# Split load of the first adjacency slice, and an on-chip indexed gather for part of the diagonal edge rows

A Trainium2 kernel in raw Bass, reviewed for correctness before it was run.

## The reference

~~~python
import numpy as np
import jax
import jax.numpy as jnp
def _softmax(x, axis=-1):
    return jax.nn.softmax(x, axis=axis)
def _gelu(x):
    return jax.nn.gelu(x, approximate=True)
def _silu(x):
    return jax.nn.silu(x)
def _sigmoid(x):
    return jax.nn.sigmoid(x)
def _layernorm(x, axis=-1, eps=1e-05):
    m = jnp.mean(x, axis=axis, keepdims=True)
    v = jnp.var(x, axis=axis, keepdims=True)
    return (x - m) / jnp.sqrt(v + eps)
def _scatter_add(tgt, idx, src, axis=0):
    return tgt.at[idx].add(src)
def _segment_sum(src, seg, n):
    return jax.ops.segment_sum(src, seg, n)
kernel_name = 'mk_adj_resnorm_d2_adj_r2_1e5351'
def setup_inputs(seed: int=0):
    np.random.seed(seed)
    _w = jnp.asarray
    def _rec_inputs():
        import jax
        import jax.numpy as jnp
        _gk = jax.random.key(seed)
        x = -0.003407 + 1.001 * jax.random.normal(jax.random.fold_in(_gk, 1), (512, 128), jnp.float32)
        _a = jax.random.bernoulli(jax.random.fold_in(_gk, 2), 0.03125, (512, 512))
        _a = jnp.logical_or(_a, jnp.swapaxes(_a, -1, -2))
        _a = jnp.logical_or(_a, jnp.eye(512, dtype=bool))
        adj = _a.astype(jnp.int32)
        return (x, adj)
    x, adj = _rec_inputs()
    def _L0_gnn_setup():
        import jax, jax.numpy as jnp
        import numpy as np
        N = 512
        H = 128
        key = jax.random.key(seed)
        k1, k2, k3, k4, k5, k6, k7 = jax.random.split(key, 7)
        s = 1.0 / np.sqrt(H)
        node_features = jax.random.normal(k1, (N, H), dtype=jnp.float32)
        adjacency_matrix = jax.random.randint(k2, (N, N), 0, 2, dtype=jnp.int32)
        edge_table = jax.random.normal(k3, (N * N, H), dtype=jnp.float32)
        w_ih = jax.random.uniform(k4, (3 * H, H), minval=-s, maxval=s, dtype=jnp.float32)
        w_hh = jax.random.uniform(k5, (3 * H, H), minval=-s, maxval=s, dtype=jnp.float32)
        b_ih = jax.random.uniform(k6, (3 * H,), minval=-s, maxval=s, dtype=jnp.float32)
        b_hh = jax.random.uniform(k7, (3 * H,), minval=-s, maxval=s, dtype=jnp.float32)
        return {'node_features': node_features, 'adjacency_matrix': adjacency_matrix, 'edge_table': edge_table, 'w_ih': w_ih, 'w_hh': w_hh, 'b_ih': b_ih, 'b_hh': b_hh}
    _L0_gnn_all = _L0_gnn_setup()
    _L0_gnn_in = {k: v for k, v in _L0_gnn_all.items() if k in ('edge_table', 'w_ih', 'w_hh', 'b_ih', 'b_hh')}
    del _L0_gnn_all
    def _L1_gnn_setup():
        import jax, jax.numpy as jnp
        import numpy as np
        N = 6144
        IN_DIM = 128
        OUT_DIM = 128
        LR_SLOPE = 0.01
        NEG_INF = -9e+16
        key = jax.random.key(seed)
        k1, k2, k3, k4 = jax.random.split(key, 4)
        emb_mat = jax.random.normal(k1, (N, IN_DIM), dtype=jnp.float32)
        adj_mat = jax.random.randint(k2, (N, N), 0, 2, dtype=jnp.int32)
        W = jax.random.normal(k3, (OUT_DIM, IN_DIM), dtype=jnp.float32) * (2.0 / (IN_DIM + OUT_DIM)) ** 0.5
        a = jax.random.normal(k4, (2 * OUT_DIM, 1), dtype=jnp.float32) * (2.0 / (2 * OUT_DIM + 1)) ** 0.5
        return {'emb_mat': emb_mat, 'adj_mat': adj_mat, 'W': W, 'a': a}
    _L1_gnn_all = _L1_gnn_setup()
    _L1_gnn_in = {k: v for k, v in _L1_gnn_all.items() if k in ('W', 'a')}
    del _L1_gnn_all
    return {'x': x, 'adj': adj, 'L0_gnn_edge_table': _L0_gnn_in['edge_table'], 'L0_gnn_w_ih': _L0_gnn_in['w_ih'], 'L0_gnn_w_hh': _L0_gnn_in['w_hh'], 'L0_gnn_b_ih': _L0_gnn_in['b_ih'], 'L0_gnn_b_hh': _L0_gnn_in['b_hh'], 'L1_gnn_W': _L1_gnn_in['W'], 'L1_gnn_a': _L1_gnn_in['a']}
def reference(x, adj, L0_gnn_edge_table, L0_gnn_w_ih, L0_gnn_w_hh, L0_gnn_b_ih, L0_gnn_b_hh, L1_gnn_W, L1_gnn_a):
    import jax
    import jax.numpy as jnp
    def _L0_gnn_ref(node_features, adjacency_matrix, edge_table, w_ih, w_hh, b_ih, b_hh):
        import jax, jax.numpy as jnp
        import numpy as np
        N = 512
        H = 128
        n, h = node_features.shape
        T = edge_table.reshape(n, n, h)
        adj = adjacency_matrix.astype(node_features.dtype)
        agg = jnp.einsum('ij,jh,ijh->ih', adj, node_features, T)
        gi = agg @ w_ih.T + b_ih
        gh = node_features @ w_hh.T + b_hh
        ir, iz, in_ = jnp.split(gi, 3, axis=-1)
        hr, hz, hn = jnp.split(gh, 3, axis=-1)
        r = jax.nn.sigmoid(ir + hr)
        z = jax.nn.sigmoid(iz + hz)
        nn_ = jnp.tanh(in_ + r * hn)
        return (1.0 - z) * nn_ + z * node_features
    def _L1_gnn_ref(emb_mat, adj_mat, W, a):
        import jax, jax.numpy as jnp
        import numpy as np
        N = 6144
        IN_DIM = 128
        OUT_DIM = 128
        LR_SLOPE = 0.01
        NEG_INF = -9e+16
        out_dim = W.shape[0]
        e_new = emb_mat @ W.T
        a1 = a[:out_dim, :]
        a2 = a[out_dim:, :]
        source_scores = e_new @ a1
        target_scores = e_new @ a2
        e = source_scores + target_scores.T
        e = jax.nn.leaky_relu(e, negative_slope=LR_SLOPE)
        e = jnp.where(adj_mat > 0, e, NEG_INF)
        attention = jax.nn.softmax(e, axis=-1)
        e_transf = attention @ e_new
        return jax.nn.relu(e_transf)
    x = _layernorm(x + _L0_gnn_ref(x, adj, L0_gnn_edge_table, L0_gnn_w_ih, L0_gnn_w_hh, L0_gnn_b_ih, L0_gnn_b_hh), axis=-1)
    x = _layernorm(x + _L1_gnn_ref(x, adj, L1_gnn_W, L1_gnn_a), axis=-1)
    return x
_drawn_inputs = setup_inputs
def setup_inputs(seed=0):
    import zlib
    import numpy as np
    out = dict(_drawn_inputs(seed))
    spreads = {}
    factors = {'L0_gnn_b_ih': 4.982, 'L0_gnn_b_hh': 6.916}
    for name, (base, spread) in spreads.items():
        noise = np.random.default_rng([zlib.crc32(name.encode()), seed]).standard_normal(out[name].shape)
        drawn = base * np.exp(spread * noise) if base else spread * noise
        out[name] = jnp.asarray(drawn.astype(out[name].dtype))
    for name, factor in factors.items():
        out[name] = (out[name] * factor).astype(out[name].dtype)
    return out
~~~

## The kernel before

This version passed the check below.

Parts that the change does not touch are left out, as marked.

~~~python
from contextlib import ExitStack
import concourse.bass as bass
from concourse import mybir
F32 = mybir.dt.float32
BF16 = mybir.dt.bfloat16
F16 = mybir.dt.float16
I32 = mybir.dt.int32
U32 = mybir.dt.uint32
ALU = mybir.AluOpType
ACT = mybir.ActivationFunctionType
P = 128
TOP = 8
SPLIT = 2
CAP_A = 8
FACTS = 2
HALVES = 2
DENSE = 128
BLOCK = 2
QUAD = 4
STRIP = 32
BATCH = 4
SINGLES = 3
SORTED_TILES = ((0, 32, 6), (32, 32, 4), (64, 64, 7), (128, 128, 10), (256, 128, 7), (384, 128, 4))
ROW_BUFFERS = 8
HOT_BUFFERS = 4
DENSE_BUFFERS = 10
EPS = 1e-5
MASKED = -9e16
LEAST = -3e38
QUAD_PACE = 13, 10
ORDER_STEP = 1
PERM_STEP = 3
SORT_STEPS = (3, 5, 8, 10, 12, 14)
B_ROUND_STEPS = (4, 5, 6, 7, 8, 9, 10, 11, 12, 13, 15)
SORT_X_STEPS = (6, 7)
FACTS_STEP = 8
OWN_STEP = 5
CENTRE_STEP = 4
BOUND_STEPS = (10, 11, 13, 15)
RING_BYTES = 2048
OPEN_STEPS = (18, 26)
WARM = (19, 4)
def resgnn_kernel(nc, x, xT, adj, adjT, own, own_T, T, w_ihT, w_hhT, b_ihT, b_hhT, W, WT, aT, out):
    N, H = x.shape
    TILES = N // P
    SPARSE = N - DENSE
    PART = SPARSE // SPLIT
    PARTS = TILES * SPLIT
    BLOCKS = DENSE // BLOCK
    QUADS = DENSE // QUAD
    GROUPS = QUADS // QUAD
    QUAD_BLOCKS = QUAD // BLOCK
    PART_BATCHES = CAP_A // BATCH
    assert H == P and GROUPS * QUAD * QUAD == DENSE and T.shape[0] == N * N
    S_TILES = len(SORTED_TILES)
    COPIES = [P // ranks for _, ranks, _ in SORTED_TILES]
    SLOTS = [slots for _, _, slots in SORTED_TILES]
    TAKEN = [COPIES[u] * SLOTS[u] for u in range(S_TILES)]
    ROUNDS = [-(-TAKEN[u] // TOP) for u in range(S_TILES)]
# ... lines 60 to 62 left out
    B_BATCHES = [(u, SLOT_0[u] + k, min(BATCH, SLOTS[u] - k)) for u in range(S_TILES - 1)
                 for k in range(0, SLOTS[u], BATCH)]
    B_BATCHES += [(S_TILES - 1, SLOT_0[-1], SLOTS[-1] - SINGLES)]
    B_BATCHES += [(S_TILES - 1, SLOT_0[-1] + k, 1) for k in range(SLOTS[-1] - SINGLES, SLOTS[-1])]
    assert 0 < SLOTS[-1] - SINGLES <= BATCH
    A_ALL = PARTS * PART_BATCHES
    ALL = A_ALL + len(B_BATCHES)
    QUAD_STEPS = [min(g for g in range(ALL) if g * QUAD_PACE[0] // QUAD_PACE[1] > m) for m in range(QUADS)]
    def size(g):
        return BATCH if g < A_ALL else B_BATCHES[g - A_ALL][2]
    def arrived(g):
        return sum(16 * size(b) for b in range(g % ROW_BUFFERS, g + 1, ROW_BUFFERS))
    with ExitStack() as ctx:
        def sb(name, shape, dt=F32):
            return ctx.enter_context(nc.sbuf_tensor(name, shape, dt))
        def sem(name):
            return ctx.enter_context(nc.semaphore(name))
        def bank(name):
            return ctx.enter_context(nc.psum_tensor(name, [P, 512], F32))
        ident = sb("ident", [P, P])
        ones = sb("ones", [P, P])
        zeros = sb("zeros", [P, 512], BF16)
        node_key = sb("node_key", [P, N])
        taken = sb("taken", [P, S_TILES])
        slot_key = sb("slot_key", [P, S_TILES * P])
        own_at = sb("own_at", [P, TILES])
        own_key = sb("own_key", [P, TILES, SPARSE])
        adj_own = sb("adj_own", [P, TILES], I32)
        own_f = sb("own_f", [P, TILES])
        own_row = sb("own_row", [P, TILES, H])
        row_off = sb("row_off", [P, TILES])
        neg_half = sb("neg_half", [P, TILES])
        x_facts = sb("x_facts", [P, TILES, H + FACTS])
        adj_j = sb("adj_j", [P, TILES, N], I32)
        adj_i = sb("adj_i", [P, TILES, N], I32)
        x_t = sb("x_t", [P, N])
        w_ih = sb("w_ih", [P, 3 * H])
        w_hh = sb("w_hh", [P, 3 * H])
        b_ih = sb("b_ih", [P, 3])
        b_hh = sb("b_hh", [P, 3])
        w_att = sb("w_att", [P, H])
        w_ext = sb("w_ext", [P, H + 2])
        centre = sb("centre", [P, P])
        a_att = sb("a_att", [P, 2])
        t_dense = sb("t_dense", [P, DENSE_BUFFERS, BLOCK, TILES * H])
        adj_d = sb("adj_d", [P, TILES, DENSE, QUAD])
        dense_out = sb("dense_out", [P, 2, H])
        key = sb("key", [P, PARTS, PART])
        key_h = sb("key_h", [P, TILES, SPARSE], F16)
        perm_h = sb("perm_h", [P, TILES, S_TILES * P], F16)
        top = sb("top", [P, PARTS, TOP])
        idx = sb("idx", [P, PARTS, CAP_A], U32)
# ... lines 115 to 134 left out
        most = sb("most", [P, 1])
        left = sb("left", [P, 1], I32)
        c_key = sb("c_key", [P, 1])
        c_row = t_dense[:, 0, 0, :].rearrange("p (c h) -> p c h", h=H)
# ... lines 139 to 165 left out
        top_score = sb("top_score", [P, TILES])
        neg_top = sb("neg_top", [P, TILES])
        prob = t_dense[:, 0:2, :, :].rearrange("p a b n -> p (a b) n")
        prob_sum = sb("prob_sum", [P, TILES])
        prob_t = t_dense[:, 2:4, :, :].rearrange("p a b (c i) -> p (a b) c i", i=P)
        x1_scaled = sb("x1_scaled", [P, TILES, H])
        eps_scaled = sb("eps_scaled", [P, TILES])
        y2 = t_dense[:, 4, 0, :].rearrange("p (t h) -> p t h", h=H)
        out_sb = t_dense[:, 4, 1, :].rearrange("p (t h) -> p t h", h=H)
        ps_agg, ps_key, ps_x, ps_sx, ps_a, ps_b, ps_r, ps_z = (
            bank(f"ps_{n}") for n in ("agg", "key", "x", "sx", "a", "b", "r", "z"))
        SORTED_BANKS = (ps_sx, ps_b)
        DENSE_BANKS = (ps_r, ps_z)
        R_BANKS = (ps_r, ps_a)
        Z_BANKS = (ps_z, ps_x)
        N_BANKS = (ps_sx, ps_b)
        Y_PLACES = ((ps_agg, 0), (ps_agg, 1), (ps_r, 0), (ps_r, 1))
        E_BANKS = (ps_key, ps_z)
        ps_t = ps_sx
        PROB_BANKS = (ps_b, ps_a, ps_x, ps_z)
        OUT_BANKS = (ps_agg, ps_r, ps_key, ps_sx)
        adj_in = [sem(f"adj_in{c}") for c in range(TILES)]
        x_in, adj_i_in, gru_in, att_in = (sem(n) for n in ("x_in", "adj_i_in", "gru_in", "att_in"))
        key_made, consts_ready, ident_zero, taken_ready = (
            sem(n) for n in ("key_made", "consts_ready", "ident_zero", "taken_ready"))
        own_key_ready, slots_ready, own_in, own_f_ready, own_made = (
            sem(n) for n in ("own_key_ready", "slots_ready", "own_in", "own_f_ready", "own_made"))
        key_in_psum, x_in_psum = sem("key_in_psum"), sem("x_in_psum")
        key_ready, top_ready, idx_ready = (sem(n) for n in ("key_ready", "top_ready", "idx_ready"))
        gathered = [sem(f"gathered{b}") for b in range(ROW_BUFFERS)]
        hot_apart, hot_made, made, added = (sem(n) for n in ("hot_apart", "hot_made", "made", "added"))
        dense_in = [sem(f"dense_in{b}") for b in range(DENSE_BUFFERS)]
        adj_d_zero, adj_d_ready, dense_made, dense_done, dense_copied, dense_folded = (
            sem(n) for n in ("adj_d_zero", "adj_d_ready", "dense_made", "dense_done", "dense_copied", "dense_folded"))
        counted, odd_ready, leaves_ready, order_ready, neg_order_ready = (
            sem(n) for n in ("counted", "odd_ready", "leaves_ready", "order_ready", "neg_order_ready"))
        diag_ready, order_spread, ranked, rank_key_ready, perm_ready = (
            sem(n) for n in ("diag_ready", "order_spread", "ranked", "rank_key_ready", "perm_ready"))
        facts_ready, x_sorted, key_h_ready, perm_h_ready, key_sorted = (
            sem(n) for n in ("facts_ready", "x_sorted", "key_h_ready", "perm_h_ready", "key_sorted"))
        s_facts_ready, spare_ready, most_ready, left_ready = (
            sem(n) for n in ("s_facts_ready", "spare_ready", "most_ready", "left_ready"))
        replaced, s_top_ready, s_sel_ready, s_row_ready = (
            sem(n) for n in ("replaced", "s_top_ready", "s_sel_ready", "s_row_ready"))
        c_adj_ready, c_turn, c_in, c_made, c_left = (
            sem(n) for n in ("c_adj_ready", "c_turn", "c_in", "c_made", "c_left"))
        bias_sum, bias_ready, hn_done, hn_ready, agg_done, agg_copied, gates_done = (
            sem(n) for n in ("bias_sum", "bias_ready", "hn_done", "hn_ready", "agg_done", "agg_copied", "gates_done"))
        tanh_r, tanh_z, r_hn, n_sum, n_ready, x_part_ready, one_z_ready, n_part_ready = (
            sem(n) for n in ("tanh_r", "tanh_z", "r_hn", "n_sum", "n_ready", "x_part_ready", "one_z_ready",
                             "n_part_ready"))
        y_turned, stats_ready, moments_ready, var_ready, rstd_ready, shift2_ready = (
            sem(n) for n in ("y_turned", "stats_ready", "moments_ready", "var_ready", "rstd_ready", "shift2_ready"))
        x1_ready = sem("x1_ready")
        att_done, att_ready, centre_ready, centred, w_ext_ready, bound_ready = (
            sem(n) for n in ("att_done", "att_ready", "centre_ready", "centred", "w_ext_ready", "bound_ready"))
        e_done, e_ready, target_diag_ready, target_done, score_ready, leaky_ready, top_score_ready, neg_top_ready = (
            sem(n) for n in ("e_done", "e_ready", "target_diag_ready", "target_done", "score_ready", "leaky_ready",
                             "top_score_ready", "neg_top_ready"))
        prob_ready, prob_turned, prob_t_ready, prob_t_by_dve, mixed, scaled = (
            sem(n) for n in ("prob_ready", "prob_turned", "prob_t_ready", "prob_t_by_dve", "mixed", "scaled"))
        y2_ready, stats2_ready, moments2_ready, var2_ready, rstd2_ready, out_ready, last_out_ready, stored = (
            sem(n) for n in ("y2_ready", "stats2_ready", "moments2_ready", "var2_ready", "rstd2_ready",
                             "out_ready", "last_out_ready", "stored"))
        CONSTS = 4
        def sorted_x(t, n=H, to=0):
            return SORTED_BANKS[t // 3][:, (t % 3) * (H + FACTS) + to:(t % 3) * (H + FACTS) + to + n]
        def half_of(h):
            return slice(h * (N // 2), (h + 1) * (N // 2))
        def extended(t, first, n):
            at = t % 2 * (H + 2) + first
            return E_BANKS[t // 2][:, at:at + n]
        def y_rows(t):
            bank, place = Y_PLACES[t]
            return bank[:, place * P:(place + 1) * P]
        block = ctx.enter_context(nc.Block())
        @block.sync
        def _(sp):
            adjT_v = adjT.rearrange("(p c) i -> p c i", c=TILES)
            T_v = T.rearrange("(i p c) h -> p i (c h)", p=P, c=TILES)
            def load_dense(k):
                if k >= DENSE_BUFFERS:
                    sp.wait_ge(dense_done, k - DENSE_BUFFERS + 1)
                i = SPARSE + k * BLOCK
                sp.dma_start(t_dense[:, k % DENSE_BUFFERS, :, :], T_v[:, i:i + BLOCK, :]).then_inc(
                    dense_in[k % DENSE_BUFFERS], 16)
            for c in range(TILES):
                sp.dma_start(adj_j[:, c, :], adjT_v[:, c, :]).then_inc(adj_in[c], 16)
                if c == 0:
                    sp.dma_start(x_facts[:, :, 0:H], x.rearrange("(p c) h -> p c h", c=TILES)).then_inc(x_in, 16)
            for k in range(2 * QUAD_BLOCKS):
                load_dense(k)
            for to, of in ((x_t, xT), (w_ih, w_ihT), (w_hh, w_hhT), (b_ih, b_ihT), (b_hh, b_hhT)):
                sp.dma_start(to[:, :], of).then_inc(gru_in, 16)
            for k in range(2 * QUAD_BLOCKS, 4 * QUAD_BLOCKS):
                load_dense(k)
            for to, of in ((w_att[:, :], W), (w_ext[:, 0:H], WT), (a_att[:, :], aT)):
                sp.dma_start(to, of).then_inc(att_in, 16)
            sp.dma_start(adj_own[:, :], own).then_inc(own_in, 16)
            sp.dma_start(own_row[:, :, :], own_T.rearrange("(p c) h -> p c h", c=TILES)).then_inc(own_in, 16)
            for k in range(4 * QUAD_BLOCKS, 8 * QUAD_BLOCKS):
                load_dense(k)
            sp.dma_start(adj_i[:, :, :], adj.rearrange("(c p) j -> p c j", p=P)).then_inc(adj_i_in, 16)
            for k in range(8 * QUAD_BLOCKS, BLOCKS):
                load_dense(k)
            sp.wait_ge(left_ready, 1)
            some_left = sp.value_load(left[0:1, 0:1], min_val=0, max_val=1)
            sp.wait_ge(dense_done, BLOCKS)
            with sp.If(some_left > 0):
                with sp.Fori(0, N, 1) as i:
                    sp.wait_ge(c_turn, i + 1)
                    sp.dma_start(t_dense[:, 0, 0:1, :], T_v[:, bass.ds(i, 1), :]).then_inc(c_in, 16)
            out_v = out.rearrange("(c p) h -> c p h", p=P)
            for t in range(TILES):
                if t < TILES - 1:
                    sp.wait_ge(out_ready, t + 1)
                else:
                    sp.wait_ge(last_out_ready, 1)
                sp.dma_start(out_v[t], out_sb[:, t, :]).then_inc(stored, 16)
            sp.wait_ge(stored, 16 * TILES)
        @block.gpsimd
        def _(pool):
            pool.iota(node_key[:, :], [[-1, N]], base=SPARSE, channel_multiplier=0,
                      allow_small_or_imprecise_dtypes=True).then_inc(key_made, 1)
            pool.iota(row_off[:, :], [[1, TILES]], base=N * SPARSE, channel_multiplier=TILES,
                      allow_small_or_imprecise_dtypes=True).then_inc(key_made, 1)
            pool.iota(own_at[:, :], [[-1, TILES]], base=SPARSE, channel_multiplier=-TILES,
                      allow_small_or_imprecise_dtypes=True).then_inc(key_made, 1)
            pool.memset(ident[:, :], 0.0).then_inc(ident_zero, 1)
            pool.memset(ones[:, :], 1.0).then_inc(consts_ready, 1)
            pool.memset(zeros[:, :], 0.0).then_inc(consts_ready, 1)
            pool.memset(neg_half[:, :], -0.5).then_inc(consts_ready, 1)
            pool.wait_ge(ident_zero, 1)
            pool.affine_select(out=ident[:, :], in_=ident[:, :], compare_op=ALU.not_equal, fill=1.0, base=0,
                               pattern=[[-1, P]], channel_multiplier=1).then_inc(consts_ready, 1)
            pool.wait_ge(consts_ready, CONSTS)
            def gather(to, at):
                return pool.indirect_dma_start(to, None, T, bass.IndirectOffsetOnAxis(ap=at, axis=0))
            def gather_batch(g, at):
                if g >= ROW_BUFFERS:
                    pool.wait_ge(added, g - ROW_BUFFERS + 1)
                for k in range(size(g)):
                    gather(rows[:, g % ROW_BUFFERS, k, :], at(k)).then_inc(gathered[g % ROW_BUFFERS], 16)
            for part in range(PARTS):
                pool.wait_ge(idx_ready, part + 1)
                for q in range(PART_BATCHES):
                    gather_batch(part * PART_BATCHES + q,
                                 lambda k: idx[:, part, q * BATCH + k:q * BATCH + k + 1])
            for j, (u, first, n) in enumerate(B_BATCHES):
                pool.wait_ge(s_row_ready, u + 1)
                gather_batch(A_ALL + j, lambda k: s_row[:, first + k:first + k + 1])
            pool.drain()
            for h in range(HALVES):
                half = half_of(h)
                pool.wait_ge(tanh_z, h + 1)
                pool.tensor_scalar(one_z[:, half], th_z[:, half], -1.0, 1.0, ALU.mult, ALU.add).then_inc(one_z_ready, 1)
            for u in range(2):
                pair = slice(2 * u, 2 * u + 2)
                pool.wait_ge(var_ready, u + 1)
                pool.tensor_tensor(rstd[:, pair], var_eps[:, pair], neg_half[:, pair], ALU.pow).then_inc(rstd_ready, 1)
            def scale_by_sum(t):
                pool.wait_ge(prob_ready, t + 1)
                pool.wait_ge(x1_ready, t + 1)
                pool.tensor_scalar(x1_scaled[:, t, :], x1[:, t, :], prob_sum[:, t:t + 1], None, ALU.mult).then_inc(
                    scaled, 1)
                pool.tensor_scalar(eps_scaled[:, t:t + 1], prob_sum[:, t:t + 1], prob_sum[:, t:t + 1], EPS,
                                   ALU.mult, ALU.mult).then_inc(scaled, 1)
            for t in range(TILES):
                scale_by_sum(t)
            for t in range(TILES):
                pool.wait_ge(var2_ready, t + 1)
                pool.tensor_tensor(rstd2[:, t:t + 1], var_eps2[:, t:t + 1], neg_half[:, 0:1], ALU.pow).then_inc(
                    rstd2_ready, 1)
                if t < TILES - 1:
                    pool.wait_ge(rstd2_ready, t + 1)
                    pool.tensor_scalar(shift2[:, t:t + 1], moments2[:, t, 0:1], rstd2[:, t:t + 1], -1.0,
                                       ALU.mult, ALU.mult).then_inc(shift2_ready, 1)
        @block.vector
        def _(dve):
            def times_key(to, adjacency, keys):
                return dve.scalar_tensor_tensor(out=to, in0=adjacency, scalar=1.0, in1=keys,
                                                op0=ALU.is_equal, op1=ALU.mult)
            def row_index(to, of, offset):
                return dve.tensor_scalar(to, of, -float(N), offset, ALU.mult, ALU.add)
            def leave_own(c):
                dve.scalar_tensor_tensor(out=own_key[:, c, :], in0=node_key[:, 0:SPARSE], scalar=own_at[:, c:c + 1],
                                         in1=node_key[:, 0:SPARSE], op0=ALU.not_equal,
                                         op1=ALU.mult).then_inc(own_key_ready, 1)
            def times_own():
                dve.wait_ge(own_in, 32)
                dve.tensor_copy(own_f[:, :], adj_own[:, :]).then_inc(own_f_ready, 1)
                dve.wait_ge(own_f_ready, 1)
                for c in range(TILES):
                    dve.scalar_tensor_tensor(out=own_row[:, c, :], in0=own_row[:, c, :], scalar=own_f[:, c:c + 1],
                                             in1=x_facts[:, c, 0:H], op0=ALU.mult, op1=ALU.mult).then_inc(own_made, 1)
            def find_a(part):
                c, q = part // SPLIT, part % SPLIT
                columns = slice(q * PART, (q + 1) * PART)
                dve.wait_ge(own_key_ready, c + 1)
                times_key(key[:, part, :], adj_j[:, c, columns], own_key[:, c, columns]).then_inc(key_ready, 1)
                dve.wait_ge(key_ready, part + 1)
                dve.max(top[:, part, :], key[:, part, :]).then_inc(top_ready, 1)
                dve.wait_ge(top_ready, part + 1)
                row_index(idx[:, part, :], top[:, part, 0:CAP_A], row_off[:, c:c + 1]).then_inc(idx_ready, 1)
            def times_x_dense(k):
                b = k % DENSE_BUFFERS
                dve.wait_ge(x_in_psum, 1)
                dve.wait_ge(dense_in[b], 16 * (k // DENSE_BUFFERS + 1))
                dve.tensor_tensor(t_dense[:, b, :, :], t_dense[:, b, :, :],
                                  ps_x[:, :].unsqueeze(1).to_broadcast([P, BLOCK, TILES * H]),
                                  ALU.mult).then_inc(dense_made, 1)
            def times_x(buffer, n, features):
                return dve.tensor_tensor(rows[:, buffer, 0:n, :], rows[:, buffer, 0:n, :],
                                         features.unsqueeze(1).to_broadcast([P, n, H]), ALU.mult)
            def drop_a(part):
                c, q = part // SPLIT, part % SPLIT
                columns = slice(q * PART, (q + 1) * PART)
                dve.scalar_tensor_tensor(out=key_h[:, c, columns], in0=key[:, part, :],
                                         scalar=top[:, part, CAP_A - 1:CAP_A], in1=key[:, part, :],
                                         op0=ALU.is_lt, op1=ALU.mult).then_inc(key_h_ready, 1)
            def order_sources():
# ... lines 387 to 392 left out
                dve.scalar_tensor_tensor(out=order_key[:, :], in0=leaves[:, :], scalar=float(N), in1=row_off[:, :],
                                         op0=ALU.mult, op1=ALU.add).then_inc(order_ready, 1)
                dve.tensor_copy(x_facts[:, :, H], row_off[:, :]).then_inc(facts_ready, 1)
                dve.tensor_copy(x_facts[:, :, H + 1], leaves[:, :]).then_inc(facts_ready, 1)
                dve.wait_ge(order_ready, 1)
                dve.tensor_scalar(neg_order[:, :], order_key[:, :], -1.0, None, ALU.mult).then_inc(neg_order_ready, 1)
            def make_perm():
# ... lines 400 to 402 left out
                dve.wait_ge(rank_key_ready, 1)
                dve.wait_ge(slots_ready, S_TILES)
                for c in range(TILES):
                    dve.tensor_scalar(perm[:, c, :], slot_key[:, :], rank_key[:, c:c + 1], None,
# ... lines 407 to 421 left out
            def find_b(r):
                u = max(u for u in range(S_TILES) if ROUND_0[u] <= r)
                if r == ROUND_0[u]:
                    dve.wait_ge(key_sorted, u + 1)
                    keys = ps_a[:, 0:SPARSE]
                else:
                    dve.wait_ge(replaced, r - u)
                    keys = s_key[:, :]
# ... lines 430 to 432 left out
                    dve.match_replace(s_key[:, :], s_top[:, r, :], keys, 0.0).then_inc(replaced, 1)
                    return
                found = s_top[:, :, :].rearrange("p r k -> p (r k)")
                slots = slice(SLOT_0[u], SLOT_0[u] + SLOTS[u])
                for q in range(COPIES[u]):
                    place = slice(q * P // COPIES[u], (q + 1) * P // COPIES[u])
                    of = ROUND_0[u] * TOP + q
                    dve.tensor_copy(s_sel[place, slots],
                                    found[place, of:of + (SLOTS[u] - 1) * COPIES[u] + 1:COPIES[u]]).then_inc(
                        s_sel_ready, 1)
            def rows_b(u):
                slots = slice(SLOT_0[u], SLOT_0[u] + SLOTS[u])
                dve.wait_ge(s_facts_ready, 2)
                dve.wait_ge(s_sel_ready, sum(COPIES[:u + 1]))
                row_index(s_row[:, slots], s_sel[:, slots], s_facts[:, u, 0:1]).then_inc(s_row_ready, 1)
            for u in range(S_TILES):
                dve.memset(taken[:, u:u + 1], float(TAKEN[u])).then_inc(taken_ready, 1)
            dve.memset(adj_d[:, :, :, :], 0.0).then_inc(adj_d_zero, 1)
            dve.wait_ge(key_made, 3)
            leave_own(0)
            leave_own(1)
            for part in range(PARTS):
                if part == SPLIT:
                    leave_own(2)
                    leave_own(3)
                dve.wait_ge(adj_in[part // SPLIT], 16)
                find_a(part)
            for part in range(PARTS):
                drop_a(part)
            for g in range(ALL):
                if g == PERM_STEP:
                    make_perm()
                if g == OWN_STEP:
                    times_own()
                if g == FACTS_STEP:
                    take_facts()
                for m in range(QUADS):
                    if g == QUAD_STEPS[m]:
                        for k in range(m * QUAD_BLOCKS, (m + 1) * QUAD_BLOCKS):
                            times_x_dense(k)
                for r in range(sum(ROUNDS)):
                    if g == B_ROUND_STEPS[r]:
                        find_b(r)
                for u in range(S_TILES):
                    if g == max(FACTS_STEP, B_ROUND_STEPS[ROUND_0[u] + ROUNDS[u] - 1]):
                        rows_b(u)
                if g == ORDER_STEP:
                    order_sources()
                dve.wait_ge(gathered[g % ROW_BUFFERS], arrived(g))
                if g < A_ALL:
                    c = g // (SPLIT * PART_BATCHES)
                    dve.wait_ge(x_in_psum, 1)
                    times_x(g % ROW_BUFFERS, BATCH, ps_x[:, c * H:(c + 1) * H]).then_inc(made, 1)
                else:
                    u, first, n = B_BATCHES[g - A_ALL]
                    times_x(g % ROW_BUFFERS, n, sorted_x(u)).then_inc(made, 1)
            dve.wait_ge(left_ready, 1)
            some_left = dve.value_load(left[0:1, 0:1], min_val=0, max_val=1)
            with dve.If(some_left > 0):
# ... lines 492 to 494 left out
                for c in range(TILES):
                    dve.tensor_copy(adj_f[:, c, :], adj_j[:, c, :]).then_inc(c_adj_ready, 1)
                dve.wait_ge(c_adj_ready, TILES)
                with dve.Fori(0, N, 1) as i:
# ... lines 499 to 502 left out
                    dve.wait_ge(c_in, i * 16 + 16)
                    dve.tensor_tensor(c_row[:, :, :], c_row[:, :, :], x_facts[:, :, 0:H], ALU.mult).then_inc(c_made, 1)
                    dve.wait_ge(c_left, i + 1)
                    dve.tensor_scalar(c_key[:, :], c_key[:, :], -1.0, None, ALU.add).then_inc(c_turn, 1)
# ... lines 507 to 612 left out
        def _(act):
            act.wait_ge(key_made, 1)
            act.copy(ps_key[:, :], node_key[:, :]).then_inc(key_in_psum, 1)
            for u, (rank, ranks, _) in enumerate(SORTED_TILES):
                act.copy(slot_key[:, u * P:(u + 1) * P].rearrange("p (q r) -> p q r", r=ranks),
                         node_key[:, rank:rank + ranks].unsqueeze(1).to_broadcast([P, COPIES[u], ranks])).then_inc(
                    slots_ready, 1)
            act.wait_ge(x_in, 16)
            act.copy(ps_x[:, :].rearrange("p (c h) -> p c h", h=H), x_facts[:, :, 0:H]).then_inc(x_in_psum, 1)
            act.wait_ge(consts_ready, CONSTS)
            def hots(g):
                if g >= HOT_BUFFERS:
                    act.wait_ge(added, g - HOT_BUFFERS + 1)
                b, n = g % HOT_BUFFERS, size(g)
                act.wait_ge(key_in_psum, 1)
                if g < A_ALL:
                    part, first = g // PART_BATCHES, g % PART_BATCHES * BATCH
                    columns = slice((part % SPLIT) * PART, (part % SPLIT + 1) * PART)
                    tops = top[:, part, first:first + n]
                    act.wait_ge(top_ready, part + 1)
                else:
                    u, first, n = B_BATCHES[g - A_ALL]
                    columns = slice(0, SPARSE)
                    tops = s_sel[:, first:first + n]
                    act.wait_ge(s_sel_ready, sum(COPIES[:u + 1]))
                width = columns.stop - columns.start
                for k in range(n):
                    last = act.activation(hot[:, b, k, 0:width], ps_key[:, columns], ACT.Abs,
                                          bias=tops[:, k:k + 1], scale=-1.0)
                last.then_inc(hot_apart, 1)
                act.wait_ge(hot_apart, g + 1)
                act.activation(hot[:, b, 0:n, 0:width], hot[:, b, 0:n, 0:width], ACT.Relu, bias=ones[:, 0:1],
                               scale=-1.0).then_inc(hot_made, 1)
            def odd_values(c):
                act.wait_ge(adj_in[c], 16)
                act.activation(adj_f[:, c, 0:SPARSE], adj_j[:, c, 0:SPARSE], ACT.Square, bias=neg_half[:, 0:1],
                               accum_out=odd_sum[:, c:c + 1]).then_inc(counted, 1)
            def count_edges(c):
                act.wait_ge(key_h_ready, SPLIT * (c + 1))
                act.activation(scratch[:, c, 0:SPARSE], key_h[:, c, :], ACT.Sign,
                               accum_out=count[:, c:c + 1]).then_inc(counted, 1)
            def dense_columns():
                for c in range(TILES):
                    act.wait_ge(adj_in[c], 16)
                act.wait_ge(adj_d_zero, 1)
                for m in range(QUAD):
                    act.copy(adj_d[:, :, :, m].rearrange("p c (g m i) -> p c g m i", m=QUAD, i=QUAD)[:, :, :, m, :],
                             adj_j[:, :, SPARSE:N].rearrange("p c (g m i) -> p c g m i", m=QUAD, i=QUAD)[:, :, :, m, :]
                             ).then_inc(adj_d_ready, 1)
            def halve_perm():
                for c in range(TILES):
                    act.wait_ge(perm_ready, c + 1)
                    act.copy(perm_h[:, c, :], perm[:, c, :]).then_inc(perm_h_ready, 1)
            def spread_order():
                act.wait_ge(order_ready, 1)
                for c in range(TILES):
                    act.mul(diag[:, c, :], ident[:, :], order_key[:, c:c + 1]).then_inc(diag_ready, 1)
            def rank():
                act.wait_ge(neg_order_ready, 1)
                act.wait_ge(order_spread, 1)
                act.wait_ge(counted, 2 * TILES)
                for c in range(TILES):
                    act.activation(scratch[:, c, :], ps_a[:, :], ACT.Sign, bias=neg_order[:, c:c + 1],
                                   accum_out=rank_sum[:, c:c + 1]).then_inc(ranked, 1)
            def node_gates():
                act.wait_ge(gru_in, 16 * 5)
                for g in range(2):
                    act.activation(b_rz[:, g:g + 1], b_ih[:, g:g + 1], ACT.Identity,
                                   bias=b_hh[:, g:g + 1]).then_inc(bias_sum, 1)
# ... lines 682 to 707 left out
            for g in range(ALL):
# ... lines 709 to 727 left out
                for group in range(GROUPS):
                    if g == QUAD_STEPS[(group + 1) * QUAD - 1] + (3 if group < GROUPS - 1 else 2):
                        copy_dense(group)
            act.wait_ge(agg_done, 1)
# ... lines 732 to 780 left out
        def _(pe):
# ... lines 782 to 794 left out
            def sort_x(u):
                pe.wait_ge(perm_ready, TILES)
                pe.wait_ge(facts_ready, 2)
                pe.wait_ge(x_in, 16)
                pe.wait_ge(w_ext_ready, 1)
                for t in range(3 * u, min(3 * u + 3, S_TILES)):
                    for c in range(TILES):
                        last = pe.matmul(sorted_x(t, H + FACTS), perm[:, c, t * P:(t + 1) * P], x_facts[:, c, :],
                                         start=(c == 0), stop=(c == TILES - 1))
                last.then_inc(x_sorted, 1)
            def wait_key_taken(u):
                if ROUNDS[u] == 1:
                    pe.wait_ge(s_top_ready, ROUND_0[u] + 1)
                else:
                    pe.wait_ge(replaced, ROUND_0[u] - u + 1)
            def sort_key(t):
# ... lines 811 to 850 left out
            def open_high_gate(gate):
                if gate == 0:
                    wait_key_taken(S_TILES - 1)
                else:
                    pe.wait_ge(made, A_ALL)
                    pe.wait_ge(dense_made, BLOCKS)
                open_gate(gate, 1)
            def add_own():
                n = SPARSE // TILES
                pe.wait_ge(own_made, TILES)
                for c in range(TILES):
                    pe.matmul(ps_agg[:, c:SPARSE:TILES], own_row[:, c, :], ident[:, 0:n], start=False, stop=False,
                              skip_group_check=True)
            for g in range(ALL):
# ... lines 865 to 884 left out
                for group in range(GROUPS):
                    if g == QUAD_STEPS[(group + 1) * QUAD - 1] + (4 if group < GROUPS - 1 else 3):
                        fold_dense(group)
                        if group == GROUPS - 1:
# ... lines 889 to 893 left out
                if g < A_ALL:
                    part = g // PART_BATCHES % SPLIT
                    columns = slice(part * PART, (part + 1) * PART)
                else:
                    columns = slice(0, SPARSE)
                pe.wait_ge(hot_made, g + 1)
# ... lines 900 to 959 left out
            def mix(t, first=0, last=TILES):
                if t == 2:
                    pe.wait_ge(prob_t_by_dve, 1)
                else:
                    pe.wait_ge(prob_t_ready, min(t, 2) + 1)
                for c in range(first, last):
# ... lines 966 to 982 left out
def kernel(x, adj, L0_gnn_edge_table, L0_gnn_w_ih, L0_gnn_w_hh, L0_gnn_b_ih, L0_gnn_b_hh, L1_gnn_W, L1_gnn_a):
# ... lines 984 to 988 left out
    H = x.shape[1]
    laid = {
# ... lines 991 to 994 left out
        "own": np.diagonal(adj).reshape(P, -1),
        "own_T": np.asarray(L0_gnn_edge_table)[::len(adj) + 1],
        "T": np.asarray(L0_gnn_edge_table),
        "w_ihT": np.asarray(L0_gnn_w_ih).T,
# ... lines 999 to 1008 left out
    for name, value in laid.items():
        value = np.ascontiguousarray(value)
        arrays[f"in_{name}"] = value
        args[name] = nc.dram_tensor(f"in_{name}", value.shape, mybir.dt.from_np(value.dtype),
                                    kind="ExternalInput").ap()
    args["out"] = nc.dram_tensor("out_x", x.shape, F32, kind="ExternalOutput").ap()
# ... lines 1015 to 1017 left out
~~~

## The change

The change aims to start the neighbour search earlier. The first adjacency slice arrives as two transfers, so that the vector engine can search its first 192 columns while the remaining columns are still on their way. A quarter of the diagonal edge-table rows is now gathered straight from `T` by the Pool queue, with row numbers made by an iota. This shortens the sync queue's load of `own_row` to the other three quarters.

~~~diff
--- before.py
+++ after.py
@@ -85,8 +85,9 @@
         node_key = sb("node_key", [P, N])
         taken = sb("taken", [P, S_TILES])
         slot_key = sb("slot_key", [P, S_TILES * P])
         own_at = sb("own_at", [P, TILES])
+        own_idx = sb("own_idx", [P, 1], I32)
         own_key = sb("own_key", [P, TILES, SPARSE])
         adj_own = sb("adj_own", [P, TILES], I32)
         own_f = sb("own_f", [P, TILES])
         own_row = sb("own_row", [P, TILES, H])
@@ -187,10 +188,10 @@
         adj_in = [sem(f"adj_in{c}") for c in range(TILES)]
         x_in, adj_i_in, gru_in, att_in = (sem(n) for n in ("x_in", "adj_i_in", "gru_in", "att_in"))
         key_made, consts_ready, ident_zero, taken_ready = (
             sem(n) for n in ("key_made", "consts_ready", "ident_zero", "taken_ready"))
-        own_key_ready, slots_ready, own_in, own_f_ready, own_made = (
-            sem(n) for n in ("own_key_ready", "slots_ready", "own_in", "own_f_ready", "own_made"))
+        own_key_ready, own_idx_ready, slots_ready, own_in, own_f_ready, own_made = (
+            sem(n) for n in ("own_key_ready", "own_idx_ready", "slots_ready", "own_in", "own_f_ready", "own_made"))
         key_in_psum, x_in_psum = sem("key_in_psum"), sem("x_in_psum")
         key_ready, top_ready, idx_ready = (sem(n) for n in ("key_ready", "top_ready", "idx_ready"))
         gathered = [sem(f"gathered{b}") for b in range(ROW_BUFFERS)]
         hot_apart, hot_made, made, added = (sem(n) for n in ("hot_apart", "hot_made", "made", "added"))
@@ -248,12 +249,13 @@
                     sp.wait_ge(dense_done, k - DENSE_BUFFERS + 1)
                 i = SPARSE + k * BLOCK
                 sp.dma_start(t_dense[:, k % DENSE_BUFFERS, :, :], T_v[:, i:i + BLOCK, :]).then_inc(
                     dense_in[k % DENSE_BUFFERS], 16)
-            for c in range(TILES):
+            sp.dma_start(adj_j[:, 0, 0:PART], adjT_v[:, 0, 0:PART]).then_inc(adj_in[0], 16)
+            sp.dma_start(adj_j[:, 0, PART:N], adjT_v[:, 0, PART:N]).then_inc(adj_in[0], 16)
+            sp.dma_start(x_facts[:, :, 0:H], x.rearrange("(p c) h -> p c h", c=TILES)).then_inc(x_in, 16)
+            for c in range(1, TILES):
                 sp.dma_start(adj_j[:, c, :], adjT_v[:, c, :]).then_inc(adj_in[c], 16)
-                if c == 0:
-                    sp.dma_start(x_facts[:, :, 0:H], x.rearrange("(p c) h -> p c h", c=TILES)).then_inc(x_in, 16)
             for k in range(2 * QUAD_BLOCKS):
                 load_dense(k)
             for to, of in ((x_t, xT), (w_ih, w_ihT), (w_hh, w_hhT), (b_ih, b_ihT), (b_hh, b_hhT)):
                 sp.dma_start(to[:, :], of).then_inc(gru_in, 16)
@@ -261,9 +263,9 @@
                 load_dense(k)
             for to, of in ((w_att[:, :], W), (w_ext[:, 0:H], WT), (a_att[:, :], aT)):
                 sp.dma_start(to, of).then_inc(att_in, 16)
             sp.dma_start(adj_own[:, :], own).then_inc(own_in, 16)
-            sp.dma_start(own_row[:, :, :], own_T.rearrange("(p c) h -> p c h", c=TILES)).then_inc(own_in, 16)
+            sp.dma_start(own_row[:, 1:TILES, :], own_T.rearrange("(p c) h -> p c h", c=TILES)[:, 1:TILES, :]).then_inc(own_in, 16)
             for k in range(4 * QUAD_BLOCKS, 8 * QUAD_BLOCKS):
                 load_dense(k)
             sp.dma_start(adj_i[:, :, :], adj.rearrange("(c p) j -> p c j", p=P)).then_inc(adj_i_in, 16)
             for k in range(8 * QUAD_BLOCKS, BLOCKS):
@@ -290,8 +292,9 @@
             pool.iota(row_off[:, :], [[1, TILES]], base=N * SPARSE, channel_multiplier=TILES,
                       allow_small_or_imprecise_dtypes=True).then_inc(key_made, 1)
             pool.iota(own_at[:, :], [[-1, TILES]], base=SPARSE, channel_multiplier=-TILES,
                       allow_small_or_imprecise_dtypes=True).then_inc(key_made, 1)
+            pool.iota(own_idx[:, :], [[0, 1]], base=0, channel_multiplier=TILES * (N + 1)).then_inc(own_idx_ready, 1)
             pool.memset(ident[:, :], 0.0).then_inc(ident_zero, 1)
             pool.memset(ones[:, :], 1.0).then_inc(consts_ready, 1)
             pool.memset(zeros[:, :], 0.0).then_inc(consts_ready, 1)
             pool.memset(neg_half[:, :], -0.5).then_inc(consts_ready, 1)
@@ -300,8 +303,10 @@
                                pattern=[[-1, P]], channel_multiplier=1).then_inc(consts_ready, 1)
             pool.wait_ge(consts_ready, CONSTS)
             def gather(to, at):
                 return pool.indirect_dma_start(to, None, T, bass.IndirectOffsetOnAxis(ap=at, axis=0))
+            pool.wait_ge(own_idx_ready, 1)
+            gather(own_row[:, 0, :], own_idx[:, 0:1]).then_inc(own_in, 16)
             def gather_batch(g, at):
                 if g >= ROW_BUFFERS:
                     pool.wait_ge(added, g - ROW_BUFFERS + 1)
                 for k in range(size(g)):
@@ -351,9 +356,9 @@
                 dve.scalar_tensor_tensor(out=own_key[:, c, :], in0=node_key[:, 0:SPARSE], scalar=own_at[:, c:c + 1],
                                          in1=node_key[:, 0:SPARSE], op0=ALU.not_equal,
                                          op1=ALU.mult).then_inc(own_key_ready, 1)
             def times_own():
-                dve.wait_ge(own_in, 32)
+                dve.wait_ge(own_in, 48)
                 dve.tensor_copy(own_f[:, :], adj_own[:, :]).then_inc(own_f_ready, 1)
                 dve.wait_ge(own_f_ready, 1)
                 for c in range(TILES):
                     dve.scalar_tensor_tensor(out=own_row[:, c, :], in0=own_row[:, c, :], scalar=own_f[:, c:c + 1],
@@ -454,9 +459,9 @@
             for part in range(PARTS):
                 if part == SPLIT:
                     leave_own(2)
                     leave_own(3)
-                dve.wait_ge(adj_in[part // SPLIT], 16)
+                dve.wait_ge(adj_in[part // SPLIT], 32 if part == 1 else 16)
                 find_a(part)
             for part in range(PARTS):
                 drop_a(part)
             for g in range(ALL):
@@ -643,18 +648,18 @@
                 act.wait_ge(hot_apart, g + 1)
                 act.activation(hot[:, b, 0:n, 0:width], hot[:, b, 0:n, 0:width], ACT.Relu, bias=ones[:, 0:1],
                                scale=-1.0).then_inc(hot_made, 1)
             def odd_values(c):
-                act.wait_ge(adj_in[c], 16)
+                act.wait_ge(adj_in[c], 32 if c == 0 else 16)
                 act.activation(adj_f[:, c, 0:SPARSE], adj_j[:, c, 0:SPARSE], ACT.Square, bias=neg_half[:, 0:1],
                                accum_out=odd_sum[:, c:c + 1]).then_inc(counted, 1)
             def count_edges(c):
                 act.wait_ge(key_h_ready, SPLIT * (c + 1))
                 act.activation(scratch[:, c, 0:SPARSE], key_h[:, c, :], ACT.Sign,
                                accum_out=count[:, c:c + 1]).then_inc(counted, 1)
             def dense_columns():
                 for c in range(TILES):
-                    act.wait_ge(adj_in[c], 16)
+                    act.wait_ge(adj_in[c], 32 if c == 0 else 16)
                 act.wait_ge(adj_d_zero, 1)
                 for m in range(QUAD):
                     act.copy(adj_d[:, :, :, m].rearrange("p c (g m i) -> p c g m i", m=QUAD, i=QUAD)[:, :, :, m, :],
                              adj_j[:, :, SPARSE:N].rearrange("p c (g m i) -> p c g m i", m=QUAD, i=QUAD)[:, :, :, m, :]
~~~

## The check

The check is the build for the chip, then a run in the instruction-level simulator with its race detector on. The run must end, and the outputs must be finite and agree with the reference within bounds. The ways it can end:

A. it passes
B. a data race: two accesses to the same memory (SBUF, PSUM or DRAM) that nothing orders, a PSUM bank conflict among them
C. a semaphore race: a wait that different increments can meet, or an increment or clear that is not ordered with a wait and can change what the wait sees
D. deadlock or hang: instructions wait on each other for ever, whether the build finds the cycle, the simulator stops, or the run times out
E. NaN or inf turns up in an output or on the way
F. wrong values: finite, but they differ from the reference by more than the check allows
G. a read of memory that was never written or still holds another tile's data, or an access out of bounds
H. the build refuses the kernel: no space, an operand or instruction that the hardware rules do not allow, or a check of the builder such as low-precision accumulation
I. the chip stops the program with an error

## The review, before the run

**Gather indices.** `own_idx` holds `p * TILES * (N + 1)`, which is 2052p. `own_T` is `edge_table[::513]`, and its view `(p c) h` puts source row 4p+c at `[p, c]`. For c = 0 the table row is 4p·513 = 2052p, so the two agree. The largest index is 127·2052 = 260604, below N·N = 262144, and int32 holds it exactly.

**`own_idx` ordering.** Pool writes it with `iota(...).then_inc(own_idx_ready, 1)`. Pool then runs `pool.wait_ge(own_idx_ready, 1)` before the gather that reads it. Safe.

**`own_row` and `own_in`.** The gather writes `[:, 0, :]` and the sync DMA writes `[:, 1:TILES, :]`, so they are disjoint and every row is covered. Three DMAs now add 16 each to `own_in`: `adj_own`, the three-quarter load and the gather. `dve.wait_ge(own_in, 48)` asks for the whole total, so no mixture of increments can meet it early. The shared semaphore is harmless here even though the increments come from two queues.

**Deadlock.** The new gather is issued before any `gather_batch` and waits only on constants. The sync DMAs for `own_in` follow eight `load_dense` calls out of ten buffers, so no `dense_done` wait stands in front of them. DVE reaches `times_own` at step 5. No cycle appears.

**Space.** `own_idx` adds four bytes per partition before padding. `RING_BYTES = 2048` hints that SBUF is kept tight, but an overflow from this is unlikely. One more gather on the descriptor ring adds little beside the existing batches of four over eight buffers.

**The `adj_in[0]` split: shapes.** PART is 192. The DMAs cover columns 0:192 and 192:512, disjoint and complete. `find_a(0)` reads 0:192 and `find_a(1)` reads 192:384. `odd_values(0)` reads 0:384 and `dense_columns` reads 384:512. The last three wait for 32, which is the full total.

**The `adj_in[0]` split: the semaphore.** This place deserves the least trust. Both transfers add to one semaphore:

`sp.dma_start(adj_j[:, 0, 0:PART], ...).then_inc(adj_in[0], 16)`
`sp.dma_start(adj_j[:, 0, PART:N], ...).then_inc(adj_in[0], 16)`

They are issued back to back with no wait between them, so both are in flight together. Part 0 then waits on `dve.wait_ge(adj_in[part // SPLIT], 32 if part == 1 else 16)`, that is 16 of 32.

The Trainium skill's page "DMA: Bandwidth & Descriptors" says that a DMA's 16 is made of separate +1 writes from up to 16 engines. It adds that completion is not FIFO per issuing engine, and that two in-flight DMAs sharing a semaphore can meet the first one's threshold before its data has landed. With 128 partitions both transfers use 16 engines. Ten increments from the first and six from the second already reach 16, while six engines of the first transfer still owe data. DVE's `times_key` would then read stale or unwritten `adj_j[:, 0, 0:192]`.

Issue order on the SP queue does not close this. No later wait protects `find_a(0)`, because `own_key_ready` concerns only Pool and DVE work.

The rest of the kernel avoids this form. `adj_in` has one semaphore per slice. `dense_in` and `gathered` have one per buffer, and reuse is held back by `dense_done` and `added`. `gru_in`, `att_in`, `own_in` and `stored` are waited on at full totals. Only the new wait for 16 accepts part of what is in flight.

A race detector should report a wait that either DMA's increments can satisfy. It might instead name the resulting read of `adj_j` as a data race. If it treats one queue's DMAs as finishing in order, the run passes, since arithmetic and layout are otherwise unchanged.

**Numerics.** The same values reach the same operations, so no change in accuracy is expected.

Chances: A 14%, B 7%, C 72%, D 1%, E 1%, F 1%, G 1%, H 2%, I 1%.

Forecast: C.

## The result

The version failed with a semaphore race.

~~~text
SemaphoreRace: DVE (I-647) waits for semaphore $100 adj_in0 >= 16, which can be met by SP (I-52) (incremented it to 16) and also by SP (I-53) (incremented it to 32): on hardware the wait may pass after either.
~~~

## The repair

A later version passed the same check. Against the failing version:

~~~diff
--- before.py
+++ after.py
@@ -180,18 +180,19 @@
         R_BANKS = (ps_r, ps_a)
         Z_BANKS = (ps_z, ps_x)
         N_BANKS = (ps_sx, ps_b)
         Y_PLACES = ((ps_agg, 0), (ps_agg, 1), (ps_r, 0), (ps_r, 1))
         E_BANKS = (ps_key, ps_z)
         ps_t = ps_sx
         PROB_BANKS = (ps_b, ps_a, ps_x, ps_z)
         OUT_BANKS = (ps_agg, ps_r, ps_key, ps_sx)
         adj_in = [sem(f"adj_in{c}") for c in range(TILES)]
+        adj_first_in, own_gathered = sem("adj_first_in"), sem("own_gathered")
         x_in, adj_i_in, gru_in, att_in = (sem(n) for n in ("x_in", "adj_i_in", "gru_in", "att_in"))
         key_made, consts_ready, ident_zero, taken_ready = (
             sem(n) for n in ("key_made", "consts_ready", "ident_zero", "taken_ready"))
         own_key_ready, own_idx_ready, slots_ready, own_in, own_f_ready, own_made = (
             sem(n) for n in ("own_key_ready", "own_idx_ready", "slots_ready", "own_in", "own_f_ready", "own_made"))
         key_in_psum, x_in_psum = sem("key_in_psum"), sem("x_in_psum")
         key_ready, top_ready, idx_ready = (sem(n) for n in ("key_ready", "top_ready", "idx_ready"))
         gathered = [sem(f"gathered{b}") for b in range(ROW_BUFFERS)]
         hot_apart, hot_made, made, added = (sem(n) for n in ("hot_apart", "hot_made", "made", "added"))
@@ -244,19 +245,19 @@
         def _(sp):
             adjT_v = adjT.rearrange("(p c) i -> p c i", c=TILES)
             T_v = T.rearrange("(i p c) h -> p i (c h)", p=P, c=TILES)
             def load_dense(k):
                 if k >= DENSE_BUFFERS:
                     sp.wait_ge(dense_done, k - DENSE_BUFFERS + 1)
                 i = SPARSE + k * BLOCK
                 sp.dma_start(t_dense[:, k % DENSE_BUFFERS, :, :], T_v[:, i:i + BLOCK, :]).then_inc(
                     dense_in[k % DENSE_BUFFERS], 16)
-            sp.dma_start(adj_j[:, 0, 0:PART], adjT_v[:, 0, 0:PART]).then_inc(adj_in[0], 16)
+            sp.dma_start(adj_j[:, 0, 0:PART], adjT_v[:, 0, 0:PART]).then_inc(adj_first_in, 16)
             sp.dma_start(adj_j[:, 0, PART:N], adjT_v[:, 0, PART:N]).then_inc(adj_in[0], 16)
             sp.dma_start(x_facts[:, :, 0:H], x.rearrange("(p c) h -> p c h", c=TILES)).then_inc(x_in, 16)
             for c in range(1, TILES):
                 sp.dma_start(adj_j[:, c, :], adjT_v[:, c, :]).then_inc(adj_in[c], 16)
             for k in range(2 * QUAD_BLOCKS):
                 load_dense(k)
             for to, of in ((x_t, xT), (w_ih, w_ihT), (w_hh, w_hhT), (b_ih, b_ihT), (b_hh, b_hhT)):
                 sp.dma_start(to[:, :], of).then_inc(gru_in, 16)
             for k in range(2 * QUAD_BLOCKS, 4 * QUAD_BLOCKS):
@@ -299,19 +300,19 @@
             pool.memset(zeros[:, :], 0.0).then_inc(consts_ready, 1)
             pool.memset(neg_half[:, :], -0.5).then_inc(consts_ready, 1)
             pool.wait_ge(ident_zero, 1)
             pool.affine_select(out=ident[:, :], in_=ident[:, :], compare_op=ALU.not_equal, fill=1.0, base=0,
                                pattern=[[-1, P]], channel_multiplier=1).then_inc(consts_ready, 1)
             pool.wait_ge(consts_ready, CONSTS)
             def gather(to, at):
                 return pool.indirect_dma_start(to, None, T, bass.IndirectOffsetOnAxis(ap=at, axis=0))
             pool.wait_ge(own_idx_ready, 1)
-            gather(own_row[:, 0, :], own_idx[:, 0:1]).then_inc(own_in, 16)
+            gather(own_row[:, 0, :], own_idx[:, 0:1]).then_inc(own_gathered, 16)
             def gather_batch(g, at):
                 if g >= ROW_BUFFERS:
                     pool.wait_ge(added, g - ROW_BUFFERS + 1)
                 for k in range(size(g)):
                     gather(rows[:, g % ROW_BUFFERS, k, :], at(k)).then_inc(gathered[g % ROW_BUFFERS], 16)
             for part in range(PARTS):
                 pool.wait_ge(idx_ready, part + 1)
                 for q in range(PART_BATCHES):
                     gather_batch(part * PART_BATCHES + q,
@@ -351,19 +352,20 @@
                 return dve.scalar_tensor_tensor(out=to, in0=adjacency, scalar=1.0, in1=keys,
                                                 op0=ALU.is_equal, op1=ALU.mult)
             def row_index(to, of, offset):
                 return dve.tensor_scalar(to, of, -float(N), offset, ALU.mult, ALU.add)
             def leave_own(c):
                 dve.scalar_tensor_tensor(out=own_key[:, c, :], in0=node_key[:, 0:SPARSE], scalar=own_at[:, c:c + 1],
                                          in1=node_key[:, 0:SPARSE], op0=ALU.not_equal,
                                          op1=ALU.mult).then_inc(own_key_ready, 1)
             def times_own():
-                dve.wait_ge(own_in, 48)
+                dve.wait_ge(own_gathered, 16)
+                dve.wait_ge(own_in, 32)
                 dve.tensor_copy(own_f[:, :], adj_own[:, :]).then_inc(own_f_ready, 1)
                 dve.wait_ge(own_f_ready, 1)
                 for c in range(TILES):
                     dve.scalar_tensor_tensor(out=own_row[:, c, :], in0=own_row[:, c, :], scalar=own_f[:, c:c + 1],
                                              in1=x_facts[:, c, 0:H], op0=ALU.mult, op1=ALU.mult).then_inc(own_made, 1)
             def find_a(part):
                 c, q = part // SPLIT, part % SPLIT
                 columns = slice(q * PART, (q + 1) * PART)
                 dve.wait_ge(own_key_ready, c + 1)
@@ -454,19 +456,19 @@
                 dve.memset(taken[:, u:u + 1], float(TAKEN[u])).then_inc(taken_ready, 1)
             dve.memset(adj_d[:, :, :, :], 0.0).then_inc(adj_d_zero, 1)
             dve.wait_ge(key_made, 3)
             leave_own(0)
             leave_own(1)
             for part in range(PARTS):
                 if part == SPLIT:
                     leave_own(2)
                     leave_own(3)
-                dve.wait_ge(adj_in[part // SPLIT], 32 if part == 1 else 16)
+                dve.wait_ge(adj_first_in if part == 0 else adj_in[part // SPLIT], 16)
                 find_a(part)
             for part in range(PARTS):
                 drop_a(part)
             for g in range(ALL):
                 if g == PERM_STEP:
                     make_perm()
                 if g == OWN_STEP:
                     times_own()
                 if g == FACTS_STEP:
@@ -643,28 +645,29 @@
                 width = columns.stop - columns.start
                 for k in range(n):
                     last = act.activation(hot[:, b, k, 0:width], ps_key[:, columns], ACT.Abs,
                                           bias=tops[:, k:k + 1], scale=-1.0)
                 last.then_inc(hot_apart, 1)
                 act.wait_ge(hot_apart, g + 1)
                 act.activation(hot[:, b, 0:n, 0:width], hot[:, b, 0:n, 0:width], ACT.Relu, bias=ones[:, 0:1],
                                scale=-1.0).then_inc(hot_made, 1)
             def odd_values(c):
-                act.wait_ge(adj_in[c], 32 if c == 0 else 16)
+                act.wait_ge(adj_first_in, 16)
+                act.wait_ge(adj_in[c], 16)
                 act.activation(adj_f[:, c, 0:SPARSE], adj_j[:, c, 0:SPARSE], ACT.Square, bias=neg_half[:, 0:1],
                                accum_out=odd_sum[:, c:c + 1]).then_inc(counted, 1)
             def count_edges(c):
                 act.wait_ge(key_h_ready, SPLIT * (c + 1))
                 act.activation(scratch[:, c, 0:SPARSE], key_h[:, c, :], ACT.Sign,
                                accum_out=count[:, c:c + 1]).then_inc(counted, 1)
             def dense_columns():
                 for c in range(TILES):
-                    act.wait_ge(adj_in[c], 32 if c == 0 else 16)
+                    act.wait_ge(adj_in[c], 16)
                 act.wait_ge(adj_d_zero, 1)
                 for m in range(QUAD):
                     act.copy(adj_d[:, :, :, m].rearrange("p c (g m i) -> p c g m i", m=QUAD, i=QUAD)[:, :, :, m, :],
                              adj_j[:, :, SPARSE:N].rearrange("p c (g m i) -> p c g m i", m=QUAD, i=QUAD)[:, :, :, m, :]
                              ).then_inc(adj_d_ready, 1)
             def halve_perm():
                 for c in range(TILES):
                     act.wait_ge(perm_ready, c + 1)
                     act.copy(perm_h[:, c, :], perm[:, c, :]).then_inc(perm_h_ready, 1)
~~~

## Which parts matter

Each of these was run through the same check:

- only the part of the repair at lines 189 to 189 (from `x_in, adj_i_in, gru_in, att_in = (sem(n) for n in ("x_in", "adj_i_in",`) of the failing version: failed with a semaphore race, as before
- the repair without its part at lines 253 to 253 (from `sp.dma_start(adj_j[:, 0, 0:PART], adjT_v[:, 0, 0:PART]).then_inc(adj_i`) of the failing version: deadlocked ("DeadlockException: Deadlock detected! / simulate(): machine quiescent with 10 timeline(s) still parked — deadlock: /   core 0 I-1276: parked on SemWait { wait: SyncWait { sync_type: semaphore, id: 123, ant_name: Some("top_ready"), wait_mode: sem_ge_imm, wait_value: Some(1), wait_reg: None }, receive_overhead_ns: 8 }")
- the repair without its part at lines 308 to 308 (from `gather(own_row[:, 0, :], own_idx[:, 0:1]).then_inc(own_in, 16)`) of the failing version: failed with a semaphore race ("SemaphoreRace: SP (I-74) increments semaphore 117:own_in from 16 to 32 and is not ordered after Pool (I-288)'s wait for it >= 16, which can be met by Pool (I-244) (incremented it to 16) and also by this update: on hardware the wait may pass after either.")
- the repair without its part at lines 360 to 360 (from `dve.wait_ge(own_in, 48)`) of the failing version: deadlocked ("DeadlockException: Deadlock detected! / simulate(): machine quiescent with 26 timeline(s) still parked — deadlock: /   core 0 I-100: parked on SemWait { wait: SyncWait { sync_type: semaphore, id: 150, ant_name: Some("dense_done"), wait_mode: sem_ge_imm, wait_value: Some(11), wait_reg: None }, receive_overhead_ns: 0 }")
- the repair without its part at lines 463 to 463 (from `dve.wait_ge(adj_in[part // SPLIT], 32 if part == 1 else 16)`) of the failing version: deadlocked ("DeadlockException: Deadlock detected! / simulate(): machine quiescent with 29 timeline(s) still parked — deadlock: /   core 0 I-1312: parked on DeviceAcquire { device: Engine { engine: Activation, component: WAIT_STAGE }, role: OTHER, parts: DeviceParts { mask: 65535, mode: 0 } }")
- the repair without its part at lines 652 to 661 (from `act.wait_ge(adj_in[c], 32 if c == 0 else 16)`) of the failing version: deadlocked ("DeadlockException: Deadlock detected! / simulate(): machine quiescent with 11 timeline(s) still parked — deadlock: /   core 0 I-1293: parked on SemWait { wait: SyncWait { sync_type: semaphore, id: 100, ant_name: Some("adj_in0"), wait_mode: sem_ge_imm, wait_value: Some(32), wait_reg: None }, receive_overhead_ns: 4 }")

## Why

**The fault.** Two transfers in flight together share one semaphore:

`sp.dma_start(adj_j[:, 0, 0:PART], adjT_v[:, 0, 0:PART]).then_inc(adj_in[0], 16)`
`sp.dma_start(adj_j[:, 0, PART:N], adjT_v[:, 0, PART:N]).then_inc(adj_in[0], 16)`

The reader of the first 192 columns waits for only half of the 32:

`dve.wait_ge(adj_in[part // SPLIT], 32 if part == 1 else 16)`

In the printed DVE code, `adj_in[0]` is waited on for parts 0 and 1 only, and only part 0 asks for 16. DVE I-647 is therefore the wait before `find_a(0)`. SP I-52 and I-53 are the two transfers. In the simulated run I-52 brought the count to 16 and I-53 brought it to 32.

Nothing makes that order hold. SP issues I-53 without waiting for I-52, so the count of 16 can come from I-53 or from a mixture of both. `find_a(0)` may then read `adj_j[:, 0, 0:192]` before it has landed. The waits for 32 are sound, because they ask for everything.

**The repair of `adj_in[0]`.** The first transfer now increments `adj_first_in`, and part 0 waits on that, so each wait for 16 has one DMA behind it. This is a cure: the wait now means that those columns have landed. `odd_values` waits on both semaphores, since it reads columns 0:384. `dense_columns` reads 384:512, which only the second transfer writes, so `adj_in[c]` at 16 is enough.

The pieces belong together:
- Declaring the semaphores alone fails as before.
- Without the change at line 253, nothing increments `adj_first_in`, part 0 waits for ever, and `top_ready` stays at 0.
- Without the changes at line 463 or lines 652 to 661, a wait for 32 remains on a semaphore that now reaches only 16.

These deadlocks come from half-applied edits.

**A second race, on `own_in`.** The failing version also let the Pool gather and two SP loads share `own_in`. With the repair minus line 308, the tool reports that SP I-74 takes `own_in` from 16 to 32 without being ordered after Pool I-288's wait for 16. Pool I-244 is the gather, the only Pool instruction that increments `own_in`. Counting from I-52, with one number for each DMA on SP, I-74 is the `adj_own` load: one `x_facts` load, three slices, four dense loads, five GRU loads, four dense loads and three attention loads lie between.

The printed Pool code has no wait on `own_in`. The wait at I-288 must therefore be one that the kernel's own Pool code does not write out. A wait to reuse descriptor-ring space would fit the indirect DMAs and `RING_BYTES`, but nothing shown confirms it.

`own_gathered` removes this race by giving the gather a semaphore that no other DMA touches. The accompanying change at line 360 is needed because `own_in` then reaches 32, never 48. The failing version has the same gather and the same SP loads on `own_in`, so it very probably holds this race too, behind the first report. The failing version with only `adj_in[0]` repaired was not run in full.

**What has nothing to do with it.** The gather indices, `own_idx` and the three-quarter load of `own_row` stay unchanged in the passing version.

## On a chip

Yes for `adj_in[0]`: the Trainium skill's page "DMA: Bandwidth & Descriptors" reports stale data measured on trn2 when two in-flight DMAs shared a semaphore and the wait passed on the later one's early increments. Here DVE could search unarrived adjacency columns and pick wrong edges. For `own_in`, nothing shown says what Pool I-288 protects, so its harm on a chip is open.

## The review in hindsight

The review chose the right letter and the right lines. The deciding step was to see that part 0 accepts "16 of 32" from two transfers "issued back to back with no wait between them", and to work out a mixture of ten and six increments.

It has one real flaw. It wrote "The shared semaphore is harmless here even though the increments come from two queues", and later "Only the new wait for 16 accepts part of what is in flight". Both rest on DVE's wait for 48 being the only wait on `own_in`. The run without line 308 shows a Pool wait for 16 on the same semaphore.

That wait is not in the printed code, so reading could not have found it directly. There was still a hint: in the code before the change, every gather increments a `gathered` semaphore that no SP load touches. The new gather was the first to break that habit, which called for "not established" in place of "harmless".

## What to carry to other kernels

When one load is split so that a consumer can start on the first piece, give each piece its own semaphore. A wait for part of the total can be met by the other piece, even when one queue issues both in order; while several DMAs on one semaphore are in flight, a wait for less than their whole total does not say which of them has landed. Keep an indirect DMA's completion semaphore apart from other queues' DMAs as well: the run above found a Pool wait on it that the printed code does not show. When moving a transfer to a new semaphore, change every wait with it, since each half-moved set that ran here either deadlocked or still raced.
